# A change to a kernel

A Trainium2 kernel in raw Bass. Each change is traced through the code before it is run; then its result is given, and at the end why.

## The inputs

From the reference program:

~~~python
kernel_name = 'mk_cond_resid_d4_seqx_r8_7f0c8b'
~~~

The reference program's inputs, by name, type and shape:

~~~text
x: float32 [32, 32, 256]
itok_B_0_7: int32 [32]
itok_Bx257_0_4111: int32 [32, 257]
itok_B_37_3939: int32 [32]
itok_B_1_198: int32 [32]
itok_B_0_6: int32 [32]
L0_cond_weights: float32 [8, 32, 32]
L1_cond_Wq: float32 [256, 256]
L1_cond_Wk: float32 [128, 256]
L1_cond_Wv: float32 [128, 256]
L1_cond_Wo: float32 [256, 256]
L1_cond_q_norm_scale: float32 [32]
L1_cond_k_norm_scale: float32 [32]
L1_cond_k_blocks: float32 [4112, 4, 16, 32]
L1_cond_v_blocks: float32 [4112, 4, 16, 32]
L2_cond_weights: float32 [200, 32, 32]
L3_cond_W: float32 [256, 256]
L3_cond_A: float32 [8, 16, 256]
L3_cond_Bm: float32 [8, 256, 16]
L3_cond_scalings: float32 [8]
~~~

## The kernel

This version passes the check below.

~~~python
import concourse.bass as bass
from concourse import mybir
from contextlib import ExitStack
F32 = mybir.dt.float32
I32 = mybir.dt.int32
U32 = mybir.dt.uint32
ALU = mybir.AluOpType
ACT = mybir.ActivationFunctionType
AX_X = mybir.AxisListType.X
P = 128
B, T, D = 32, 32, 256
G, HPG, HD = 4, 2, 32
H = G * HPG
BLOCK, NBLK, NPHYS = 16, 257, 4112
WINDOW = 128
SCALE = 256.0 ** -0.5
EPS = 1e-6
NT = B * T // P
BPT = P // T
NS = WINDOW // BLOCK + 3
NW = 3
SP_ = NS * BLOCK
CH = (96, 80)
NU = NW * B
GB = 8
NG = B // GB
PG = 12 * GB
NR = NS * GB
NO = (NS - NW) * GB
KVW = 2 * G * HD
BIG = 1e30
PI = 3.1415925
TWO_PI = (6.28125, 0.0019350051879882812, 3.019916050561733e-07)
MAGIC = 12582912.0
_C = [("ident", 128), ("ones", 128), ("u1", NU), ("j0", NU), ("invf", 16), ("s8", NG + 1), ("b257", NG + 1), ("own", NG), ("t", 1),
      ("j1", NT), ("aid", 1), ("halfpi", 1)]
C_AT, NC_ = {}, 0
for _n, _w in _C:
    C_AT[_n] = (NC_, _w)
    NC_ += _w
_I = [("kvtok", NT), ("kvrow", NG + 1), ("kvb", B), ("subj", NT), ("cond", NT), ("adapt", B), ("row", NT)]
I_AT, NI_ = {}, 0
for _n, _w in _I:
    I_AT[_n] = (NI_, _w)
    NI_ += _w
NPOS = NT + NG + 1 + B
NMASK = WINDOW // BLOCK + 1
NA = BLOCK - 1 + T
HT = NT // 2
MR = 12
PR = 3
def program(nc, x, ints, consts, fdata, table, masks, kv, w0, w2, wqkv, wo, w3, ball, out):
    kv_new = nc.dram_tensor("kv_new", (NU, BLOCK * KVW), F32, kind="Internal").ap()
    v_win = nc.dram_tensor("v_win", (NG, NS, BLOCK, GB, P), F32, kind="Internal").ap()
    x_rows = x.rearrange("(i p) f -> p i f", p=P)
    out_rows = out.rearrange("(i p) f -> p i f", p=P)
    ctx = ExitStack()
    with ctx:
        def sb(name, shape, dt=F32):
            return ctx.enter_context(nc.sbuf_tensor(name, shape, dt))
        def pb(name, shape, dt=F32):
            return ctx.enter_context(nc.psum_tensor(name, shape, dt))
        def sem(name):
            return ctx.enter_context(nc.semaphore(name))
        cst = sb("cst", [P, NC_])
        ii = sb("ii", [P, NI_], I32)
        fd = sb("fd", [P, 65])
        xs = sb("xs", [P, NT, D])
        wqkv_sb = sb("wqkv_sb", [P, 2, 512])
        wo_sb = sb("wo_sb", [P, HPG, D])
        w3_sb = sb("w3_sb", [P, 2, 384])
        ball_sb = sb("ball_sb", [P, D])
        win = sb("win", [PG, NG, BLOCK * KVW])
        KT = sb("KT", [P, 2, GB, NS, BLOCK])
        qT = sb("qT", [P, B, HPG, T])
        mask = sb("mask", [P, MR, SP_])
        w0bd = sb("w0bd", [P, NT, P])
        w2bd = sb("w2bd", [P, NT, P])
        x0T = sb("x0T", [P, NT, 2, P])
        q = sb("q", [P, NT, H * HD])
        kvn = sb("kvn", [P, NT, KVW])
        sq = sb("sq", [P, HT, H * HD])
        yn = sb("yn", [P, HT, H * HD])
        tc_ = sb("tc_", [P, HT, H * HD])
        ts_ = sb("ts_", [P, HT, H * HD])
        st = sb("st", [P, 8, HT * H])
        cosT = sb("cosT", [P, NT, 16])
        sinT = sb("sinT", [P, NT, 16])
        sc1 = sb("sc1", [P, 4, 16])
        CC = sb("CC", [P, NT, 4, 16])
        SS = sb("SS", [P, NT, 4, 16])
        m3 = sb("m3", [P, B])
        ia = sb("ia", [P, 2, NPOS], I32)
        fa = sb("fa", [P, 2, NPOS])
        i0 = sb("i0", [P, NT], I32)
        i2 = sb("i2", [P, NT], I32)
        it = sb("it", [P, NG + 1], I32)
        fr = sb("fr", [P, 4, NG + 1])
        tb = sb("tb", [PG, NG + 1], I32)
        tbf = sb("tbf", [PG, NG + 1])
        tbk = sb("tbk", [PG, NG], I32)
        rep = sb("rep", [NU, 2, NU])
        wr = sb("wr", [P, 2, NU])
        wt = sb("wt", [P, 2, NW, NT])
        iov = sb("iov", [PG, NG], I32)
        isc = sb("isc", [P, NT], I32)
        im = sb("im", [P, B], I32)
        imf = sb("imf", [P, B])
        tk = sb("tk", [P, 8, NT])
        tw = sb("tw", [P, 2, 2, NT])
        tj = sb("tj", [P, NU])
        mx = sb("mx", [P, B, 2])
        nmx = sb("nmx", [P, B, 2])
        ssum = sb("ssum", [P, B, 2])
        rs = sb("rs", [P, B, 2])
        V = sb("V", [CH[0], 2, 2, GB, P])
        own = V[:, :, :, :, :].rearrange("p a c b f -> p (a c b f)")
        scratch = KT[:, :, :, :, :].rearrange("p a b s o -> p (a b s o)")
        m_a, m_b, m_c = (scratch[:, k * NT * NU:(k + 1) * NT * NU].rearrange("p (i u) -> p i u", u=NU)
                         for k in range(3))
        sm = sb("sm", [P, 2, 2, SP_])
        pr = sb("pr", [P, PR, 2, SP_])
        PT = sb("PT", [CH[0], 2, 2, 2, P])
        oT = sb("oT", [P, 2, HPG, P])
        x1 = sb("x1", [P, 2, D])
        x2T = sb("x2T", [P, 2, 2, P])
        xaT = sb("xaT", [P, 2, P])
        res = sb("res", [P, 2, D])
        def C(name):
            a, w = C_AT[name]
            return cst[:, a:a + w]
        def I(name):
            a, w = I_AT[name]
            return ii[:, a:a + w]
        ident = C("ident")
        ps = [pb(f"ps{i}", [P, 512]) for i in range(8)]
        PS_S, PS_P, PS_W, PS_Q, PS_O, PS_X, PS_Y = (0, 1), 2, 3, 4, 5, 6, 7
        names = ("ints consts fdata wqkv wo w3 ball tab pre it rep repp im tbz i0 i2 own tbk row cand pch trig sin rope idx "
                 "w0bd w2bd w3i x0p x0s kvp kve qp qe xtp xte sqs ss rt inv rot qtp qte wp we wev vst "
                 "scp smx nm ex rc pn ptp pte ob oe x1p x1e x2p x2e xap xae yp ye dch").split()
        S = {n: sem("s_" + n) for n in names}
        win_sem = [sem(f"s_win_{i}") for i in range(NG)]
        w0_sem = [sem(f"s_w0_{i}") for i in range(NT)]
        w2_sem = [sem(f"s_w2_{i}") for i in range(NT)]
        ov_sem = [sem(f"s_ov_{i}") for i in range(NG)]
        v_sem = [sem(f"s_v_{i}") for i in range(NG)]
        x_sem = [sem(f"s_x_{i}") for i in range(2)]
        tabown = sem("s_tabown")
        mask_sem = [sem(f"s_mask_{i}") for i in range(MR)]
        sc_sem = sem("s_sc")
        out_sem = [sem(f"s_out_{i}") for i in range(2)]
        block = ctx.enter_context(nc.Block())
        LAG_P, LAG_O = 2, 3
        def tail_tile(n, stage):
            m = n - LAG_O - stage
            return m // BPT if m >= 0 and m % BPT == BPT - 1 and m < B else None
        STEPS = B + LAG_O + 6
        WF = BLOCK // 4
        def window_fill_at(n):
            first = 1 if n < GB else GB - WF
            f = (n // GB + 1) * WF + n % GB - first
            return f if first <= n % GB < first + WF and n < B and f < NG * WF else None
        def window_bank(f):
            return (PS_W, PS_Q, PS_X, PS_Y)[f] if f < WF else PS_W
        X_FIRST = 4
        X_AT = {1: (4, 5, 6, 7)}
        Q_AT = {6: 4, 7: 5, 8: 6, 9: 7}
        def u_row(a, n=NT, m=NU):
            return a.unsqueeze(1).broadcast_to([P, n, m])
        def u_col(a, n=NT, m=NU):
            return a.unsqueeze(2).broadcast_to([P, n, m])
        off_b = fa[:, 1, NT + NG + 1:NPOS]
        def part(n):
            return (G if n < 2 else H), n % 2
        def rope_operands(n):
            nh, half = part(n)
            w, a = nh * HD, 2 if n < 2 else 0
            tiles = slice(HT * half, HT * half + HT)
            def heads(t):
                return t.rearrange("p i (h d) -> p i h d", d=HD)
            def table(t):
                return t[:, tiles, a:a + 2, :].rearrange("p i a d -> p i (a d)").unsqueeze(2)\
                    .broadcast_to([P, HT, nh, HD])
            return (heads((kvn if n < 2 else q)[:, tiles, 0:w]), heads(yn[:, :, 0:w]), heads(tc_[:, :, 0:w]),
                    heads(ts_[:, :, 0:w]), table(CC), table(SS),
                    st[:, 7, 0:nh * HT].rearrange("p (i h) -> p i h", h=nh).unsqueeze(3).broadcast_to([P, HT, nh, HD]))
        @block.sync
        def _(sp):
            sp.dma_start(ii[:, :], ints).then_inc(S["ints"], 16)
            sp.dma_start(cst[:, :], consts).then_inc(S["consts"], 16)
            for half in range(2):
                tiles = slice(HT * half, HT * half + HT)
                sp.dma_start(xs[:, tiles, :], x_rows[:, tiles, :]).then_inc(x_sem[half], 16)
            sp.wait_ge(S["own"], 16)
            sp.dma_start(kv_new, own).then_inc(S["pre"], 16)
            for g in range(NG):
                sp.wait_ge(ov_sem[g], 16)
                rows = win[:, g, :].rearrange("p (o c) -> p o c", c=KVW)[:, :, P:KVW]
                for s in range(NS):
                    sp.dma_start(v_win[g, s].rearrange("o b f -> b o f"), rows[GB * s:GB * s + GB])\
                        .then_inc(S["vst"], 16)
                sp.wait_ge(S["vst"], 16 * NS * (g + 1))
                if g >= 2:
                    sp.wait_ge(S["ob"], GB * (g - 1))
                v_rows = v_win[g].rearrange("s o b f -> (s o) (b f)")
                for c in range(2):
                    sp.dma_start(V[0:CH[c], g % 2, c, :, :].rearrange("p b f -> p (b f)"),
                                 v_rows[c * CH[0]:c * CH[0] + CH[c], :]).then_inc(v_sem[g], 16)
        @block.gpsimd
        def _(pool):
            def gather(dst, src, idx, s, **kw):
                pool.indirect_dma_start(out=dst, out_offset=None, in_=src,
                                        in_offset=bass.IndirectOffsetOnAxis(ap=idx, axis=0), **kw).then_inc(s, 16)
            def load_mask(b):
                if b >= MR:
                    pool.wait_ge(S["smx"], 2 * (b - MR + 1))
                gather(mask[:, b % MR, :], masks, im[:, b:b + 1], mask_sem[b % MR])
            def load_mix(wbd, w, idx, i, sems):
                gather(wbd[:, i, :], w, idx[:, i:i + 1], sems[i])
            def load_table(g):
                gather(tb[:, g:g + 1], table, it[0:PG, g:g + 1], tabown if g == NG else S["tab"],
                       bounds_check=B * NBLK - 1, oob_is_err=False)
            def load_window(g):
                gather(win[:, g, :], kv, tbk[:, g:g + 1], win_sem[g], bounds_check=NPHYS - 1, oob_is_err=False)
            placed = [0]
            def order(ins):
                placed[0] += 1
                ins.then_inc(S["pch"], 1)
                pool.wait_ge(S["pch"], placed[0])
            nc.gpsimd.memset(tb[:, :], 2 * NPHYS).then_inc(S["tbz"], 1)
            pool.wait_ge(S["i0"], 1)
            for i in range(2):
                load_mix(w0bd, w0, i0, i, w0_sem)
            pool.wait_ge(S["it"], 1)
            pool.wait_ge(S["tbz"], 1)
            load_table(NG)
            for i in range(2, 4):
                load_mix(w0bd, w0, i0, i, w0_sem)
            for g in range(NG):
                load_table(g)
            pool.wait_ge(tabown, 16)
            gather(own, kv, tb[:, NG:NG + 1], S["own"], bounds_check=NPHYS - 1, oob_is_err=False)
            for i in range(4, NT):
                load_mix(w0bd, w0, i0, i, w0_sem)
            pool.wait_ge(S["row"], 3)
            order(nc.gpsimd.tensor_tensor(tj[:, :].rearrange("p (k b) -> p k b", k=NW),
                                 C("j0").rearrange("p (k b) -> p k b", k=NW),
                                 off_b.unsqueeze(1).broadcast_to([P, NW, B]), ALU.subtract))
            order(nc.gpsimd.tensor_tensor(m_b[:, :, :], u_row(tj[:, :]), u_col(tk[:, 4, :]), ALU.add))
            nc.gpsimd.tensor_tensor(m_b[:, :, 0:B], m_b[:, :, 0:B], m_c[:, :, 0:B], ALU.mult)\
                .then_inc(S["cand"], 1)
            nc.gpsimd.tensor_tensor(m_b[:, :, 2 * B:NU], m_b[:, :, 2 * B:NU], m_c[:, :, 2 * B:NU], ALU.mult)\
                .then_inc(S["cand"], 1)
            pool.wait_ge(S["im"], 1)
            for b in range(2):
                load_mask(b)
            pool.wait_ge(S["tbk"], 1)
            load_window(0)
            for b in range(2, 4):
                load_mask(b)
            load_window(1)
            for b in range(4, 6):
                load_mask(b)
            pool.wait_ge(S["idx"], 1)
            pool.wait_ge(S["pre"], 16)
            for i in range(NT):
                pool.wait_ge(S["kve"], i + 1)
                pool.wait_ge(S["rot"], i // HT + 1)
                pool.indirect_dma_start(
                    out=kv_new.rearrange("u (o c) -> (u o) c", o=BLOCK),
                    out_offset=bass.IndirectOffsetOnAxis(ap=isc[:, i:i + 1], axis=0),
                    in_=kvn[:, i, :], in_offset=None,
                    bounds_check=NU * BLOCK - 1, oob_is_err=False).then_inc(sc_sem, 16)
            pool.wait_ge(sc_sem, 16 * NT)
            def residual_2(i):
                pool.wait_ge(w2_sem[i], 16)
                nc.gpsimd.tensor_tensor(w2bd[:, i, :], w2bd[:, i, :], ident, ALU.add).then_inc(S["w2bd"], 1)
            def overlay(g):
                pool.wait_ge(win_sem[g], 16)
                gather(win[:, g, :], kv_new, iov[:, g:g + 1], ov_sem[g], bounds_check=NU - 1, oob_is_err=False)
            overlay(0)
            overlay(1)
            raw, y, tc, tsn, cc, ss, inv = rope_operands(3)
            combine = nc.gpsimd.tensor_tensor
            pool.wait_ge(S["qe"], NT)
            pool.wait_ge(S["rot"], 3)
            combine(tc, raw, cc, ALU.mult)
            order(combine(tsn, raw, ss, ALU.mult))
            combine(y[:, :, :, 0:16], tc[:, :, :, 0:16], tsn[:, :, :, 16:32], ALU.subtract)
            order(combine(y[:, :, :, 16:32], tc[:, :, :, 16:32], tsn[:, :, :, 0:16], ALU.add))
            for b in range(6, 8):
                load_mask(b)
            pool.wait_ge(S["inv"], 4)
            combine(raw, y, inv, ALU.mult).then_inc(S["rot"], 1)
            for b in range(8, MR):
                load_mask(b)
            for i in range(4):
                load_mix(w2bd, w2, i2, i, w2_sem)
            pool.wait_ge(v_sem[0], 32)
            load_window(2)
            load_window(3)
            for i in range(4):
                residual_2(i)
            load_mix(w2bd, w2, i2, 4, w2_sem)
            load_mix(w2bd, w2, i2, 5, w2_sem)
            overlay(2)
            for b in range(MR, MR + 4):
                load_mask(b)
            overlay(3)
            load_mix(w2bd, w2, i2, 6, w2_sem)
            load_mix(w2bd, w2, i2, 7, w2_sem)
            for b in range(MR + 4, MR + 6):
                load_mask(b)
            for i in range(4, NT):
                residual_2(i)
            for b in range(MR + 6, B):
                load_mask(b)
        def acopy(dst, src):
            return nc.scalar.activation(dst, src, ACT.Copy)
        def window_out(f, copy):
            g, o = f // WF, 4 * (f % WF)
            engine = nc.scalar if copy is acopy else nc.vector
            engine.wait_ge(S["wp"], f + 1)
            copy(KT[:, g % 2, :, :, o:o + 4].rearrange("p b s o -> p o s b"),
                 ps[window_bank(f)][:, 0:4 * NR].rearrange("p (o s b) -> p o s b", o=4, b=GB))\
                .then_inc(S["we" if copy is acopy else "wev"], 1)
        @block.scalar
        def _(act):
            act.dma_start(wqkv_sb[:, :, :], wqkv).then_inc(S["wqkv"], 16)
            act.dma_start(fd[:, :], fdata).then_inc(S["fdata"], 16)
            act.wait_ge(S["trig"], 1)
            nc.scalar.activation(sinT[:, :, :], sinT[:, :, :], ACT.Sin).then_inc(S["sin"], 1)
            nc.scalar.activation(cosT[:, :, :], cosT[:, :, :], ACT.Sin, bias=C("halfpi"), scale=-1.0)\
                .then_inc(S["sin"], 1)
            act.dma_start(wo_sb[:, :, :], wo).then_inc(S["wo"], 16)
            act.dma_start(w3_sb[:, :, :], w3).then_inc(S["w3"], 16)
            act.dma_start(ball_sb[:, :], ball).then_inc(S["ball"], 16)
            def x0T_out(i):
                act.wait_ge(S["x0p"], i + 1)
                acopy(x0T[:, i, :, :].rearrange("p a b -> p (a b)"), ps[i % 2][:, 0:256]).then_inc(S["x0s"], 1)
            def squares(n):
                nh, half = part(n)
                tiles = slice(HT * half, HT * half + HT)
                if n >= 1:
                    act.wait_ge(S["ss"], n)
                src = kvn if n < 2 else q
                act.wait_ge(S["kve" if n < 2 else "qe"], HT * (half + 1))
                nc.scalar.activation(sq[:, :, 0:nh * HD], src[:, tiles, 0:nh * HD], ACT.Square).then_inc(S["sqs"], 1)
            def root(n):
                nh, _half = part(n)
                act.wait_ge(S["ss"], n + 1)
                nc.scalar.activation(st[:, 1, 0:nh * HT], st[:, 0, 0:nh * HT], ACT.Sqrt).then_inc(S["rt"], 1)
            def q_raw(i):
                act.wait_ge(S["qp"], i + 1)
                acopy(q[:, i, :], ps[4 + i % 2][:, 0:256]).then_inc(S["qe"], 1)
            def x0_out(i):
                act.wait_ge(S["xtp"], i + 1)
                acopy(xs[:, i, :], ps[6 + i % 2][:, 0:256]).then_inc(S["xte"], 1)
            x0T_out(0)
            for i in range(NT):
                if i == HT:
                    x0T_out(i)
                if i + 1 not in (HT, NT):
                    x0T_out(i + 1)
                act.wait_ge(S["kvp"], i + 1)
                acopy(kvn[:, i, :], ps[2 + i % 2][:, 0:KVW]).then_inc(S["kve"], 1)
                if i == HT - 1:
                    squares(0)
                    root(0)
            squares(1)
            for i in range(HT):
                q_raw(i)
            root(1)
            squares(2)
            for i in range(HT, NT):
                q_raw(i)
            root(2)
            squares(3)
            for i in range(X_FIRST):
                x0_out(i)
            for f in (0, 1):
                window_out(f, acopy)
            root(3)
            for n in range(STEPS):
                if (i := tail_tile(n, 5)) is not None:
                    act.wait_ge(S["yp"], i + 1)
                    if i >= 2:
                        act.wait_ge(out_sem[i % 2], 16 * (i // 2))
                    acopy(res[:, i % 2, :], ps[PS_Y][:, 0:256]).then_inc(S["ye"], 1)
                    act.wait_ge(S["ye"], i + 1)
                    act.dma_start(out_rows[:, i, :], res[:, i % 2, :]).then_inc(out_sem[i % 2], 16)
                m = n - LAG_P
                if 0 <= m < B:
                    act.wait_ge(S["ptp"], m + 1)
                    if m >= 2:
                        act.wait_ge(S["ob"], m - 1)
                    for c in range(2):
                        last = acopy(PT[0:CH[c], m % 2, c, :, :].rearrange("p b c -> p (b c)"),
                                     ps[PS_P][0:CH[c], 256 * c:256 * c + 256])
                    last.then_inc(S["pte"], 1)
                for i in X_AT.get(n, ()):
                    x0_out(i)
                if (f := window_fill_at(n)) is not None:
                    window_out(f, acopy)
                if n < B:
                    act.wait_ge(S["nm"], n + 1)
                    if n >= PR:
                        act.wait_ge(S["ptp"], n - PR + 1)
                    for p in range(2):
                        nc.scalar.activation(pr[:, n % PR, p, :], sm[:, n % 2, p, :], ACT.Exp,
                                             bias=nmx[:, n, p:p + 1], scale=SCALE,
                                             accum_out=ssum[:, n, p:p + 1]).then_inc(S["ex"], 1)
            for j in range(2):
                act.wait_ge(out_sem[j], 16 * NT // 2)
        @block.vector
        def _(dve):
            chain = [0]
            def link(ins):
                chain[0] += 1
                ins.then_inc(S["dch"], 1)
                dve.wait_ge(S["dch"], chain[0])
            v = nc.vector
            dve.wait_ge(S["ints"], 16)
            v.scalar_tensor_tensor(out=i0[:, :], in0=I("subj"), scalar=float(P), in1=I("row"), op0=ALU.mult,
                                   op1=ALU.add).then_inc(S["i0"], 1)
            v.scalar_tensor_tensor(out=i2[:, :], in0=I("cond"), scalar=float(P), in1=I("row"), op0=ALU.mult,
                                   op1=ALU.add).then_inc(S["i2"], 1)
            v.tensor_scalar(ia[:, 0, :], ii[:, 0:NPOS], 4, None, ALU.arith_shift_right)
            link(v.tensor_scalar(ia[:, 1, :], ii[:, 0:NPOS], 15, None, ALU.bitwise_and))
            link(v.tensor_copy(fa[:, :, :], ia[:, :, :]))
            slot_row = fa[:, 0, NT:NT + NG + 1]
            slot_b = fa[:, 0, NT + NG + 1:NPOS]
            off_tok = fa[:, 1, 0:NT]
            dve.wait_ge(S["consts"], 16)
            link(v.tensor_tensor(fr[:, 0, :], slot_row, C("s8"), ALU.add))
            link(v.tensor_scalar(fr[:, 0, :], fr[:, 0, :], 0.0, float(NBLK - 1), ALU.max, ALU.min))
            v.tensor_tensor(it[:, :], fr[:, 0, :], C("b257"), ALU.add).then_inc(S["it"], 1)
            ang, red = cosT, SS[:, :, 0, :]
            link(v.tensor_scalar(tk[:, 0, :], I("kvtok"), C("t"), None, ALU.add))
            link(v.tensor_tensor(ang[:, :, :], tk[:, 0, :].unsqueeze(2).broadcast_to([P, NT, 16]),
                                 C("invf").unsqueeze(1).broadcast_to([P, NT, 16]), ALU.mult))
            turns = CC[:, :, 0, :]
            link(v.tensor_scalar(turns, ang[:, :, :], 1.0 / 6.283185307179586, MAGIC, ALU.mult, ALU.add))
            link(v.tensor_scalar(turns, turns, MAGIC, None, ALU.subtract))
            src = ang[:, :, :]
            for piece in TWO_PI:
                link(v.scalar_tensor_tensor(out=red, in0=turns, scalar=-piece, in1=src,
                                            op0=ALU.mult, op1=ALU.add))
                src = red
            link(v.tensor_scalar(red, red, PI, -PI, ALU.min, ALU.max))
            v.tensor_copy(sinT[:, :, :], red)
            v.scalar_tensor_tensor(out=cosT[:, :, :], in0=red, scalar=-1.0, in1=red,
                                   op0=ALU.mult, op1=ALU.max).then_inc(S["trig"], 1)
            link(v.tensor_scalar(imf[:, :], slot_b, float(NMASK - 1), float(NA), ALU.min, ALU.mult))
            v.scalar_tensor_tensor(out=im[:, :], in0=off_b, scalar=C("t"), in1=imf[:, :],
                                   op0=ALU.add, op1=ALU.add).then_inc(S["im"], 1)
            def mixing(wbd, sems, i, name):
                dve.wait_ge(sems[i], 16)
                v.tensor_tensor(wbd[:, i, :], wbd[:, i, :], ident, ALU.add).then_inc(S[name], 1)
            for i in range(HT):
                mixing(w0bd, w0_sem, i, "w0bd")
            link(v.tensor_scalar(tk[:, 1, :], off_tok, C("t"), None, ALU.add))
            v.tensor_scalar(tk[:, 2, :], tk[:, 1, :], 15.5, None, ALU.is_gt)
            link(v.tensor_scalar(tk[:, 3, :], tk[:, 1, :], 31.5, None, ALU.is_gt))
            link(v.tensor_tensor(tk[:, 4, :], tk[:, 2, :], tk[:, 3, :], ALU.add))
            v.scalar_tensor_tensor(out=tk[:, 4, :], in0=tk[:, 4, :], scalar=-16.0, in1=tk[:, 1, :],
                                   op0=ALU.mult, op1=ALU.add).then_inc(S["row"], 1)
            dve.wait_ge(S["row"], 1)
            off_row, o_col = u_row(off_b, NT, B), u_col(tk[:, 4, :], NT, B)
            v.tensor_tensor(m_c[:, :, 0:B], o_col, off_row, ALU.is_ge).then_inc(S["row"], 1)
            v.tensor_tensor(m_c[:, :, 2 * B:NU], o_col, off_row, ALU.is_lt).then_inc(S["row"], 1)
            dve.wait_ge(S["fdata"], 16)
            link(v.tensor_scalar(sc1[:, :, :].rearrange("p a b -> p (a b)"), fd[:, 0:64], 1.0, None, ALU.add))
            v.tensor_scalar(m3[:, :], I("adapt"), C("aid"), fd[:, 64:65], ALU.is_equal, ALU.mult)
            dve.wait_ge(S["sin"], 2)
            for dst, src in ((CC, cosT), (SS, sinT)):
                ins = v.tensor_tensor(dst[:, :, :, :], src[:, :, :].unsqueeze(2).broadcast_to([P, NT, 4, 16]),
                                      sc1[:, :, :].unsqueeze(1).broadcast_to([P, NT, 4, 16]), ALU.mult)
            link(ins)
            def rope(n, stages=range(6)):
                raw, y, tc, tsn, cc, ss, inv = rope_operands(n)
                nh, _half = part(n)
                s = [st[:, k, 0:nh * HT] for k in range(8)]
                for stage in stages:
                    if stage == 0:
                        dve.wait_ge(S["sqs"], n + 1)
                        link(v.tensor_reduce(s[2].rearrange("p (i h) -> p i h", h=nh), sq[:, :, 0:nh * HD].rearrange("p i (h d) -> p i h d", d=HD), AX_X,
                                             ALU.add))
                        v.tensor_scalar(s[0], s[2], 1.0 / HD, EPS, ALU.mult, ALU.add).then_inc(S["ss"], 1)
                    elif stage == 1:
                        v.tensor_tensor(tc, raw, cc, ALU.mult)
                    elif stage == 2:
                        link(v.tensor_tensor(tsn, raw, ss, ALU.mult))
                    elif stage == 3:
                        v.tensor_tensor(y[:, :, :, 0:16], tc[:, :, :, 0:16], tsn[:, :, :, 16:32], ALU.subtract)
                        v.tensor_tensor(y[:, :, :, 16:32], tc[:, :, :, 16:32], tsn[:, :, :, 0:16], ALU.add)
                    elif stage == 4:
                        dve.wait_ge(S["rt"], n + 1)
                        link(v.reciprocal(s[3], s[1]))
                        link(v.tensor_tensor(s[4], s[3], s[3], ALU.mult))
                        link(v.tensor_tensor(s[5], s[4], s[0], ALU.mult))
                        link(v.tensor_scalar(s[6], s[5], -0.5, 1.5, ALU.mult, ALU.add))
                        v.tensor_tensor(s[7], s[3], s[6], ALU.mult).then_inc(S["inv"], 1)
                        if n < 3:
                            dve.wait_ge(S["inv"], n + 1)
                    else:
                        v.tensor_tensor(raw, y, inv, ALU.mult).then_inc(S["rot"], 1)
            def spread(k, src):
                v.tensor_scalar(rep[:, k, :], ident[0:NU, 0:NU], src, None, ALU.mult).then_inc(S["rep"], 1)
            def spread_out(k):
                dve.wait_ge(S["repp"], k + 1)
                link(v.tensor_copy(wr[:, k, :], ps[7][:, P * k:P * k + NU]))
            dve.wait_ge(tabown, 16)
            dve.wait_ge(S["tab"], 16 * NG)
            link(v.tensor_copy(tbf[:, :], tb[:, :]))
            v.tensor_tensor(tbk[:, :], tbf[:, 0:NG], C("own")[0:PG], ALU.add).then_inc(S["tbk"], 1)
            spread(0, tbf[:, NG:NG + 1])
            spread_out(0)
            link(v.tensor_tensor(m_a[0:PG, 0:NG + 1, :], u_row(wr[:, 0, :], NG + 1)[0:PG], tbf[:, :].unsqueeze(2)
                                 .broadcast_to([PG, NG + 1, NU]), ALU.is_equal))
            link(v.tensor_tensor(m_a[0:PG, 0:NG + 1, :], m_a[0:PG, 0:NG + 1, :], u_row(C("u1"), NG + 1)[0:PG],
                                 ALU.mult))
            link(v.tensor_reduce(fr[0:PG, 1, :], m_a[0:PG, 0:NG + 1, :], AX_X, ALU.max))
            spread(1, fr[0:PG, 1, NG:NG + 1])
            link(v.tensor_scalar(fr[0:PG, 2, :], fr[0:PG, 1, :], 0.5, 4096.0, ALU.is_lt, ALU.mult))
            v.scalar_tensor_tensor(out=iov[:, :], in0=fr[0:PG, 1, 0:NG], scalar=-1.0, in1=fr[0:PG, 2, 0:NG],
                                   op0=ALU.add, op1=ALU.add)
            rope(0, range(4))
            for i in range(HT, NT):
                mixing(w0bd, w0_sem, i, "w0bd")
            rope(0, range(4, 6))
            spread_out(1)
            for j in range(BPT):
                quarter = slice(32 * j, 32 * j + 32)
                ins = v.tensor_copy(wt[quarter, :, :, :],
                                    wr[quarter, :, :].rearrange("p a (k i j) -> p a k i j", k=NW, j=BPT)[:, :, :, :, j])
            link(ins)
            v.tensor_tensor(tw[:, 0, :, :], wt[:, :, 1, :], wt[:, :, 0, :], ALU.subtract)
            link(v.tensor_tensor(tw[:, 1, :, :], wt[:, :, 2, :], wt[:, :, 1, :], ALU.subtract))
            v.tensor_tensor(tw[:, 0, :, :], tw[:, 0, :, :], u_row(tk[:, 2, :], 2, NT), ALU.mult)
            link(v.tensor_tensor(tw[:, 1, :, :], tw[:, 1, :, :], u_row(tk[:, 3, :], 2, NT), ALU.mult))
            link(v.tensor_tensor(tw[:, 0, :, :], tw[:, 0, :, :], tw[:, 1, :, :], ALU.add))
            link(v.tensor_tensor(tw[:, 0, :, :], tw[:, 0, :, :], wt[:, :, 0, :], ALU.add))
            blk_tok, rep_tok = tw[:, 0, 0, :], tw[:, 0, 1, :]
            dve.wait_ge(S["cand"], 2)
            link(v.tensor_tensor(m_a[:, :, :], u_row(wr[:, 0, :]), u_col(blk_tok), ALU.is_equal))
            link(v.tensor_tensor(m_b[:, :, :], m_b[:, :, :], m_a[:, :, :], ALU.mult))
            link(v.tensor_reduce(tk[:, 5, :], m_b[:, :, :], AX_X, ALU.max))
            link(v.tensor_tensor(tk[:, 6, :], tk[:, 5, :], C("j1"), ALU.is_gt))
            link(v.scalar_tensor_tensor(out=tk[:, 7, :], in0=rep_tok, scalar=float(BLOCK), in1=tk[:, 4, :],
                                        op0=ALU.mult, op1=ALU.add))
            link(v.scalar_tensor_tensor(out=tk[:, 7, :], in0=tk[:, 6, :], scalar=65536.0, in1=tk[:, 7, :],
                                        op0=ALU.mult, op1=ALU.add))
            v.tensor_scalar(isc[:, :], tk[:, 7, :], -float(BLOCK), None, ALU.add).then_inc(S["idx"], 1)
            def q_out(i, bank):
                dve.wait_ge(S["qtp"], i + 1)
                v.tensor_copy(qT[:, BPT * i:BPT * i + BPT, :, :].rearrange("p b h t -> p h b t"),
                              ps[bank][:, 0:256].rearrange("p (h b t) -> p h b t", h=HPG, b=BPT))\
                    .then_inc(S["qte"], 1)
            for n in range(1, 3):
                rope(n)
            for i in range(HT):
                q_out(i, i % 2)
            rope(3, range(1))
            for f in (2, 3):
                window_out(f, v.tensor_copy)
            dve.wait_ge(S["w3"], 16)
            for c in range(2):
                v.tensor_tensor(w3_sb[:, c, c * P:(c + 1) * P], w3_sb[:, c, c * P:(c + 1) * P], ident, ALU.add)\
                    .then_inc(S["w3i"], 1)
            for n in range(STEPS):
                if (i := tail_tile(n, 1)) is not None:
                    dve.wait_ge(S["ob"], BPT * (i + 1))
                    v.tensor_copy(oT[:, i % 2, :, :].rearrange("p h (b t) -> p b h t", b=BPT),
                                  ps[PS_O][:, 0:256].rearrange("p (b h t) -> p b h t", b=BPT, h=HPG))\
                        .then_inc(S["oe"], 1)
                if (i := tail_tile(n, 2)) is not None:
                    dve.wait_ge(S["x1p"], i + 1)
                    v.tensor_tensor(x1[:, i % 2, :], ps[PS_X][:, 0:256], xs[:, i, :], ALU.add).then_inc(S["x1e"], 1)
                if (i := tail_tile(n, 3)) is not None:
                    dve.wait_ge(S["x2p"], i + 1)
                    v.tensor_copy(x2T[:, i % 2, :, :].rearrange("p a b -> p (a b)"), ps[PS_X][:, 256:512])\
                        .then_inc(S["x2e"], 1)
                if (i := tail_tile(n, 4)) is not None:
                    dve.wait_ge(S["xap"], i + 1)
                    v.tensor_tensor(xaT[:, i % 2, :].rearrange("p (b t) -> p b t", b=BPT),
                                    ps[PS_X][:, 0:P].rearrange("p (b t) -> p b t", b=BPT),
                                    m3[:, BPT * i:BPT * i + BPT].unsqueeze(2).broadcast_to([P, BPT, T]),
                                    ALU.mult).then_inc(S["xae"], 1)
                if n < B:
                    dve.wait_ge(S["scp"], n + 1)
                    dve.wait_ge(mask_sem[n % MR], 16 * (n // MR + 1))
                    if n >= 2:
                        dve.wait_ge(S["ex"], 2 * (n - 1))
                    for p in range(2):
                        v.tensor_tensor_reduce(
                            out=sm[:, n % 2, p, :], in0=ps[PS_S[p]][:, 0:SP_], in1=mask[:, n % MR, :],
                            scale=1.0, scalar=-3e38, op0=ALU.add, op1=ALU.max, accum_out=mx[:, n, p:p + 1])\
                            .then_inc(S["smx"], 1)
                    dve.wait_ge(S["smx"], 2 * (n + 1))
                    v.tensor_scalar(nmx[:, n, :], mx[:, n, :], -SCALE, None, ALU.mult).then_inc(S["nm"], 1)
                m = n - 1
                if 0 <= m < B:
                    dve.wait_ge(S["ex"], 2 * (m + 1))
                    v.reciprocal(rs[:, m, :], ssum[:, m, :]).then_inc(S["rc"], 1)
                    dve.wait_ge(S["rc"], m + 1)
                    v.tensor_tensor(pr[:, m % PR, :, :], pr[:, m % PR, :, :],
                                    rs[:, m, :].unsqueeze(2).broadcast_to([P, 2, SP_]), ALU.mult)\
                        .then_inc(S["pn"], 1)
                if n == 0:
                    rope(3, [4])
                if n in Q_AT:
                    q_out(Q_AT[n], PS_Q)
        @block.tensor
        def _(pe):
            mm = nc.tensor.matmul
            pe.wait_ge(S["consts"], 16)
            def replicate(k):
                pe.wait_ge(S["rep"], k + 1)
                mm(ps[7][:, P * k:P * k + NU], C("ones")[0:NU, :], rep[:, k, :], start=True, stop=True)\
                    .then_inc(S["repp"], 1)
            def x0(i):
                if i % HT == 0:
                    pe.wait_ge(x_sem[i // HT], 16)
                pe.wait_ge(S["w0bd"], i + 1)
                if i >= 2:
                    pe.wait_ge(S["x0s"], i - 1)
                for c in range(2):
                    last = mm(ps[i % 2][:, c * P:(c + 1) * P], xs[:, i, c * P:(c + 1) * P], w0bd[:, i, :],
                              start=True, stop=True)
                last.then_inc(S["x0p"], 1)
            def project(i, bank, cols, done):
                for c in range(2):
                    last = mm(ps[bank][:, 0:256], x0T[:, i, c, :], wqkv_sb[:, c, cols:cols + 256], start=(c == 0),
                              stop=(c == 1))
                last.then_inc(S[done], 1)
            x0(0)
            pe.wait_ge(S["wqkv"], 16)
            for i in range(NT):
                if i == HT:
                    x0(i)
                if i + 1 not in (HT, NT):
                    x0(i + 1)
                pe.wait_ge(S["x0s"], i + 1)
                if i >= 2:
                    pe.wait_ge(S["kve"], i - 1)
                project(i, 2 + i % 2, 256, "kvp")
                if i == 1:
                    replicate(0)
                if i == HT - 1:
                    replicate(1)
            for i in range(NT):
                if i >= 2:
                    pe.wait_ge(S["qe"], i - 1)
                project(i, 4 + i % 2, 0, "qp")
            def q_transpose(i, bank):
                pe.wait_ge(S["rot"], 3 + i // HT)
                for h in range(HPG):
                    last = nc.tensor.transpose(ps[bank][:, h * P:(h + 1) * P], q[:, i, h * P:(h + 1) * P], ident)
                last.then_inc(S["qtp"], 1)
            for i in range(HT):
                if i >= 2:
                    pe.wait_ge(S["qte"], i - 1)
                q_transpose(i, i % 2)
            def residual(i):
                if i == 1:
                    pe.wait_ge(S["idx"], 1)
                if i >= 2:
                    pe.wait_ge(S["xte"], i - 1)
                mm(ps[6 + i % 2][:, 0:256], w0bd[:, i, :], xs[:, i, :], start=True, stop=True).then_inc(S["xtp"], 1)
            for i in range(X_FIRST):
                residual(i)
            def window_fill(f):
                g, o = f // WF, 4 * (f % WF)
                if f % WF == 0:
                    pe.wait_ge(ov_sem[g], 16)
                if f in (2, 3):
                    pe.wait_ge(S["xte"], X_FIRST)
                if f >= WF:
                    pe.wait_ge(S["we"], max(1, f - 2))
                for k in range(4):
                    last = nc.tensor.transpose(ps[window_bank(f)][:, k * NR:(k + 1) * NR],
                                               win[0:NR, g, (o + k) * KVW:(o + k) * KVW + P], ident[0:NR, 0:NR])
                last.then_inc(S["wp"], 1)
            pe.wait_ge(S["qe"], NT)
            for f in range(WF):
                window_fill(f)
            pe.wait_ge(S["qte"], HT)
            def scores(b):
                if b % GB == 0:
                    pe.wait_ge(S["we"], WF * (b // GB + 1) - 2)
                    if b == 0:
                        pe.wait_ge(S["wev"], 2)
                if b == BPT * HT:
                    pe.wait_ge(S["qte"], NT)
                if b >= 1:
                    pe.wait_ge(S["smx"], 2 * b)
                for g in range(G):
                    rows = slice(32 * g, 32 * g + 32)
                    last = mm(ps[PS_S[g // 2]][64 * (g % 2):64 * (g % 2) + 64, 0:SP_],
                              qT[rows, b, :, :].rearrange("p h t -> p (h t)"),
                              KT[rows, b // GB % 2, b % GB, :, :].rearrange("p s o -> p (s o)"), start=True, stop=True)
                last.then_inc(S["scp"], 1)
            def p_transpose(b):
                pe.wait_ge(S["pn"], b + 1)
                if b >= 1:
                    pe.wait_ge(S["pte"], b)
                for c in range(2):
                    for p in range(2):
                        last = nc.tensor.transpose(ps[PS_P][0:CH[c], (2 * c + p) * P:(2 * c + p + 1) * P],
                                                   pr[:, b % PR, p, c * CH[0]:c * CH[0] + CH[c]], ident)
                last.then_inc(S["ptp"], 1)
            def pv(b):
                pe.wait_ge(S["pte"], b + 1)
                if b % GB == 0:
                    pe.wait_ge(v_sem[b // GB], 32)
                j = b % BPT
                if j == 0 and b >= BPT:
                    pe.wait_ge(S["oe"], b // BPT)
                for g in range(G):
                    for c in range(2):
                        last = mm(ps[PS_O][32 * g:32 * g + 32, 64 * j:64 * j + 64],
                                  V[0:CH[c], b // GB % 2, c, b % GB, 32 * g:32 * g + 32],
                                  PT[0:CH[c], b % 2, c, g // 2, 64 * (g % 2):64 * (g % 2) + 64],
                                  start=(c == 0), stop=(c == 1))
                last.then_inc(S["ob"], 1)
            def tail_x1(i):
                if i == 0:
                    pe.wait_ge(S["wo"], 16)
                pe.wait_ge(S["oe"], i + 1)
                if i >= 1:
                    pe.wait_ge(S["xae"], i)
                for h in range(HPG):
                    last = mm(ps[PS_X][:, 0:256], oT[:, i % 2, h, :], wo_sb[:, h, :], start=(h == 0),
                              stop=(h == HPG - 1))
                last.then_inc(S["x1p"], 1)
            def tail_x2(i):
                pe.wait_ge(S["x1e"], i + 1)
                pe.wait_ge(S["w2bd"], i + 1)
                for c in range(2):
                    last = mm(ps[PS_X][:, 256 + c * P:256 + (c + 1) * P], x1[:, i % 2, c * P:(c + 1) * P],
                              w2bd[:, i, :], start=True, stop=True)
                last.then_inc(S["x2p"], 1)
            def tail_xa(i):
                if i == 0:
                    pe.wait_ge(S["w3i"], 2)
                pe.wait_ge(S["x2e"], i + 1)
                for c in range(2):
                    last = mm(ps[PS_X][:, 0:P], w3_sb[:, c, 256:384], x2T[:, i % 2, c, :], start=(c == 0),
                              stop=(c == 1))
                last.then_inc(S["xap"], 1)
                if i >= 1:
                    pe.wait_ge(S["ye"], i)
                for c in range(2):
                    mm(ps[PS_Y][:, 0:256], x2T[:, i % 2, c, :], w3_sb[:, c, 0:256], start=(c == 0), stop=False)
            def tail_y(i):
                if i == 0:
                    pe.wait_ge(S["ball"], 16)
                pe.wait_ge(S["xae"], i + 1)
                mm(ps[PS_Y][:, 0:256], xaT[:, i % 2, :], ball_sb[:, :], start=False, stop=True)\
                    .then_inc(S["yp"], 1)
            for n in range(STEPS):
                if n < B:
                    scores(n)
                if 0 <= n - LAG_P < B:
                    p_transpose(n - LAG_P)
                for i in X_AT.get(n, ()):
                    residual(i)
                if (f := window_fill_at(n)) is not None:
                    window_fill(f)
                if n in Q_AT:
                    if n - 1 in Q_AT:
                        pe.wait_ge(S["qte"], Q_AT[n])
                    q_transpose(Q_AT[n], PS_Q)
                for stage, tail in ((1, tail_x1), (2, tail_x2), (3, tail_xa), (4, tail_y)):
                    if (i := tail_tile(n, stage)) is not None:
                        tail(i)
                if 0 <= n - LAG_O < B:
                    pv(n - LAG_O)
def _constants(np):
    p = np.arange(P)
    c = np.zeros((P, NC_), np.float32)
    def put(name, a):
        o, w = C_AT[name]
        c[:, o:o + w] = a
    put("ident", np.eye(P))
    u = np.arange(NU)
    put("ones", 1.0)
    put("u1", u + 1)
    put("j0", T * (u % B) + BLOCK * (u // B) + 1)
    half = HD // 2
    put("invf", np.float32(1.0) / np.float32(10000.0) ** (np.arange(half, dtype=np.float32) / np.float32(half)))
    slot = np.repeat((p // GB)[:, None], NG + 1, axis=1)
    slot[:, NG] = NS - NW + p // B
    batch = GB * np.arange(NG + 1)[None, :] + (p % GB)[:, None]
    batch[:, NG] = p % B
    put("s8", slot - WINDOW // BLOCK)
    put("b257", NBLK * batch + 65536 * (slot >= NS))
    put("own", 2 * NPHYS * ((p >= NO) & (p < NR))[:, None])
    put("t", (p % T)[:, None])
    put("j1", P * np.arange(NT)[None, :] + p[:, None] + 1)
    put("aid", (p // 16)[:, None])
    put("halfpi", np.pi / 2)
    return c
def _masks(np):
    s, a, rel = np.ogrid[0:NMASK, 0:NA, 0:SP_]
    seen = (rel > a) & (rel <= a + WINDOW) & (rel >= WINDOW - BLOCK * s)
    return np.where(seen, 0.0, -BIG).astype(np.float32).reshape(NMASK * NA, SP_)
def kernel(**inputs):
    import numpy as np
    import concourse.bacc as bacc
    from concourse.bass_utils import run_bass_kernel_spmd as run
    a = {k: np.asarray(v) for k, v in inputs.items()}
    def tok(v):
        return np.repeat(v.reshape(NT, BPT).T, T, axis=0)
    def row(v):
        return np.broadcast_to(v[None, :], (P, B))
    kvl = a["itok_B_37_3939"].astype(np.int32)
    ints = np.concatenate([tok(kvl), np.tile(kvl.reshape(NG, GB).T, (P // GB, 1)),
                           np.tile(kvl, BPT)[:, None], row(kvl),
                           tok(a["itok_B_0_7"].astype(np.int32)),
                           tok(a["itok_B_1_198"].astype(np.int32)), row(a["itok_B_0_6"].astype(np.int32)),
                           np.repeat(np.arange(P, dtype=np.int32)[:, None], NT, axis=1)], axis=1)
    kvc = np.empty((NPHYS, BLOCK, 2, G, HD), np.float32)
    kvc[:, :, 0] = a["L1_cond_k_blocks"].transpose(0, 2, 1, 3)
    kvc[:, :, 1] = a["L1_cond_v_blocks"].transpose(0, 2, 1, 3)
    fdata = np.concatenate([np.broadcast_to(a["L1_cond_q_norm_scale"][None, :], (P, HD)),
                            np.broadcast_to(a["L1_cond_k_norm_scale"][None, :], (P, HD)),
                            np.repeat(a["L3_cond_scalings"], 16)[:, None]], axis=1)
    def blocks(w):
        wide = np.zeros((w.shape[0], BPT, HD, BPT, HD), np.float32)
        for j in range(BPT):
            wide[:, j, :, j, :] = w
        return wide.reshape(-1, P)
    def split(w):
        return w.reshape(2, P, -1).transpose(1, 0, 2)
    wq = a["L1_cond_Wq"].reshape(G, HPG, HD, D).transpose(1, 0, 2, 3).reshape(H * HD, D)
    wqkv = split(np.concatenate([wq, a["L1_cond_Wk"], a["L1_cond_Wv"]], axis=0).T)
    wo = a["L1_cond_Wo"].T.reshape(G, HPG, HD, D).transpose(0, 2, 1, 3).reshape(P, HPG, D)
    w3 = split(np.concatenate([a["L3_cond_W"].T, a["L3_cond_A"].reshape(P, D).T], axis=1))
    arrays = {
        "x": a["x"].reshape(B * T, D), "ints": ints, "consts": _constants(np), "fdata": fdata,
        "table": a["itok_Bx257_0_4111"].astype(np.int32).reshape(B * NBLK, 1),
        "kv": kvc.reshape(NPHYS, BLOCK * KVW),
        "w0": blocks(a["L0_cond_weights"]), "w2": blocks(a["L2_cond_weights"]), "masks": _masks(np),
        "wqkv": wqkv, "wo": wo, "w3": w3,
        "ball": a["L3_cond_Bm"].transpose(0, 2, 1).reshape(P, D),
    }
    arrays = {k: np.ascontiguousarray(v) for k, v in arrays.items()}
    nc = bacc.Bacc("TRN2", target_bir_lowering=False, num_devices=1)
    aps = {k: nc.dram_tensor(k, v.shape, mybir.dt.from_np(v.dtype), kind="ExternalInput").ap()
           for k, v in arrays.items()}
    out = nc.dram_tensor("out", (B * T, D), F32, kind="ExternalOutput").ap()
    program(nc, aps["x"], aps["ints"], aps["consts"], aps["fdata"], aps["table"], aps["masks"], aps["kv"], aps["w0"], aps["w2"],
            aps["wqkv"], aps["wo"], aps["w3"], aps["ball"], out)
    r = run(nc, [arrays], core_ids=[0])
    return np.asarray(r.results[0]["out"]).reshape(B, T, D)
~~~

## The check

Each version is built for the chip and then run in the instruction-level simulator with its race detector on. The run must end, and the outputs must be finite and agree with the reference within bounds. A version can fail by a data race, a semaphore race, a deadlock, NaN or inf, wrong values, a read of memory that it has not written, or a refusal by the build. The simulator fills memory that was never written with NaN and refuses most reads of bytes that still belong to an earlier tile.

## Change 1, to the kernel above

~~~diff
--- before.py
+++ after.py
@@ -162,9 +162,9 @@
             return f if first <= n % GB < first + WF and n < B and f < NG * WF else None
         def window_bank(f):
             return (PS_W, PS_Q, PS_X, PS_Y)[f] if f < WF else PS_W
-        X_FIRST = 4
-        X_AT = {1: (4, 5, 6, 7)}
-        Q_AT = {6: 4, 7: 5, 8: 6, 9: 7}
+        X_FIRST = 6
+        X_AT = {2: (6, 7)}
+        Q_AT = {2: ((4, PS_Q), (5, PS_X), (6, PS_Y), (7, PS_O))}
         def u_row(a, n=NT, m=NU):
             return a.unsqueeze(1).broadcast_to([P, n, m])
         def u_col(a, n=NT, m=NU):
@@ -525,10 +525,10 @@
             link(v.tensor_scalar(fr[0:PG, 2, :], fr[0:PG, 1, :], 0.5, 4096.0, ALU.is_lt, ALU.mult))
             v.scalar_tensor_tensor(out=iov[:, :], in0=fr[0:PG, 1, 0:NG], scalar=-1.0, in1=fr[0:PG, 2, 0:NG],
                                    op0=ALU.add, op1=ALU.add)
-            rope(0, range(4))
+            rope(0, range(1))
             for i in range(HT, NT):
                 mixing(w0bd, w0_sem, i, "w0bd")
-            rope(0, range(4, 6))
+            rope(0, range(1, 6))
             spread_out(1)
             for j in range(BPT):
                 quarter = slice(32 * j, 32 * j + 32)
@@ -609,8 +609,8 @@
                         .then_inc(S["pn"], 1)
                 if n == 0:
                     rope(3, [4])
-                if n in Q_AT:
-                    q_out(Q_AT[n], PS_Q)
+                for i, bank in Q_AT.get(n, ()):
+                    q_out(i, bank)
         @block.tensor
         def _(pe):
             mm = nc.tensor.matmul
@@ -655,6 +655,8 @@
                 project(i, 4 + i % 2, 0, "qp")
             def q_transpose(i, bank):
                 pe.wait_ge(S["rot"], 3 + i // HT)
+                if i == HT:
+                    pe.wait_ge(S["xte"], NT)
                 for h in range(HPG):
                     last = nc.tensor.transpose(ps[bank][:, h * P:(h + 1) * P], q[:, i, h * P:(h + 1) * P], ident)
                 last.then_inc(S["qtp"], 1)
@@ -715,8 +717,8 @@
                 if b % GB == 0:
                     pe.wait_ge(v_sem[b // GB], 32)
                 j = b % BPT
-                if j == 0 and b >= BPT:
-                    pe.wait_ge(S["oe"], b // BPT)
+                if j == 0:
+                    pe.wait_ge(*((S["oe"], b // BPT) if b else (S["qte"], NT)))
                 for g in range(G):
                     for c in range(2):
                         last = mm(ps[PS_O][32 * g:32 * g + 32, 64 * j:64 * j + 64],
@@ -768,10 +770,8 @@
                     residual(i)
                 if (f := window_fill_at(n)) is not None:
                     window_fill(f)
-                if n in Q_AT:
-                    if n - 1 in Q_AT:
-                        pe.wait_ge(S["qte"], Q_AT[n])
-                    q_transpose(Q_AT[n], PS_Q)
+                for i, bank in Q_AT.get(n, ()):
+                    q_transpose(i, bank)
                 for stage, tail in ((1, tail_x1), (2, tail_x2), (3, tail_xa), (4, tail_y)):
                     if (i := tail_tile(n, stage)) is not None:
                         tail(i)
~~~

### Trace

1. The hunks in diff order.
- Constants: `X_FIRST` 4→6; `X_AT` becomes `{2: (6, 7)}`. `Q_AT` becomes one list at n=2, tiles 4..7 in banks `PS_Q`=4, `PS_X`=6, `PS_Y`=7, `PS_O`=5.
- Vector, `rope(0)`: stages 1-3 move behind the four `mixing` calls for tiles 4..7. This touches `tc_`, `ts_`, `yn`, `kvn`, `w0bd`.
- Vector loop: `q_out(i, bank)` runs four times at n=2 (semaphores `qtp`, `qte`).
- `q_transpose`: new wait `xte >= NT` (8) at i=4.
- `pv`: for b=0 a new wait `qte >= 8`; for b=4, 8, ... still `oe >= b//4`.
- Tensor loop: four `q_transpose` calls in a row, and the wait `qte >= Q_AT[n]` is gone.

2. Pre-loop residuals. PE runs `residual(0..5)` on banks 6, 7, 6, 7, 6, 7. From i=2 each waits `xte >= i-1`: residual(4) waits for 3 and residual(5) for 4, the evacuations of tiles 2 and 3 from the same banks. ScalarE runs `for i in range(X_FIRST): x0_out(i)`, six trips, so `xte` reaches 6 before the loop. `w0bd` tiles 4 and 5 were already awaited by `x0(i)` on PE. `xs[:, i, :]` is overwritten only after `xtp >= i+1`, that is, after the matmul reading it.

3. Do the window fills meet a residual in banks 6 and 7? Fills 2 and 3 do `if f in (2, 3): pe.wait_ge(S["xte"], X_FIRST)`, now 6. ScalarE reaches 6 without needing either fill: its `window_out(0)` and `(1)` come after. Before `x0_out` it needs only `ss` 3, from `rope(2)`. VectorE's `window_out(2)`, `(3)` wait `wp` 3 and 4, after its `rope(3, range(1))`, whose `sqs` 4 ScalarE gives before `x0_out`. No cycle here.

4. Residuals 6 and 7 at n=2. Their banks held fills 2 and 3, read by VectorE. `scores(0)` waited `wev >= 2`, so those reads are over. Residual(6) waits `xte >= 5` and residual(7) `xte >= 6`, both met before the loop. ScalarE at n=2 waits `ptp >= 1`; PE's `p_transpose(0)` precedes the residuals. Then `x0_out(6)` and `x0_out(7)` raise `xte` to 8. Next `window_out(5)` waits `wp >= 6`, and `window_fill(5)` precedes the q transposes on PE. Fill 5 waits `we >= 3`, which `window_out(4)` gives at ScalarE's n=1.

5. Is each of the four banks free for q transposes?
- Bank 4: the q projections were drained by `qe >= NT` before the fills; fill 1 was drained by `we >= 2` in `scores(0)`.
- Bank 6: residual 6, drained by `xte >= 8`.
- Bank 7: residual 7, the same wait. `replicate` results there were read before `idx`, which residual(1) awaited.
- Bank 5: the last use was odd q projections, drained by `qe >= NT`.
ScalarE works in bank 2 and bank 3 otherwise, so no neighbour shares a bank. Since each tile has its own bank, the removed `qte` wait protected only the reuse of bank 4, which no longer happens.

6. Does `rot >= 4` at n=2 deadlock? The fourth `rot` is GpSimd's `combine(raw, y, inv, ...)`, behind `inv >= 4`. VectorE gives that at n=0 by `rope(3, [4])`, behind `rt >= 4` from `root(3)`, issued before ScalarE's loop. GpSimd's earlier steps are scatters, overlays 0 and 1, `qe`, `rot >= 3` and masks 6 and 7, which have no `smx` wait because b < 12. None waits on a loop step of PE. Besides that `rt >= 4`, VectorE's n=0 needs from the other engines `scp` 1 and mask 0 only. The chain is open.

7. VectorE at n=2: it waits `scp` 3 (given by PE before its q transposes), then `ex` 2, then for m=1 `ex` 4, from ScalarE's n=1. `pn` 2 follows, then `q_out(4..7)` waits `qtp` 5..8. PE at n=2 needs `pn` 1 for `p_transpose(0)` and `smx` 4 for `scores(2)`, both from VectorE's n=1. It needs nothing behind VectorE's `q_out`. ScalarE's n=2 needs `nm` 3, issued before `q_out`. PE at n=3 needs `smx` 6 and `pn` 2, also before. So no ring.

8. Bank 5 at `pv(0)`, n=3. VectorE reads tile 7 from it; `pe.wait_ge(*((S["oe"], b // BPT) if b else (S["qte"], NT)))` yields `qte >= 8` for b=0. `qte` has only VectorE increments: four early, four at n=2. At b=4 it is `oe >= 1`, at b=28 `oe >= 7`, as before. `pv` opens each quadrant and closes its two-matmul group before another opens, so bits left by a transpose are cleared by `start`.

9. Banks 6 and 7 in the tail: first `tail_x1(0)` at n=7 and `tail_xa(0)` at n=9. PE passed `qte >= 8` at n=3, so tiles 5 and 6 are read out. `xs` for the VectorE addition is ordered through `x1p`, since PE passed `xte >= 8`.

10. `qT` tiles 4..7 cover batches 16..31. `scores` at n=3..15 read batches below 16, and `scores(16)` waits `qte >= NT`. Disjoint, then ordered. The `q` operand is written by GpSimd for tiles 4..7 before `rot` 4.

11. Moved `rope(0)` stages. Stage 0 still waits `sqs >= 1`, which follows `kve >= 4`, so `raw` is present when stage 1 reads it later. `mixing` touches only `w0bd` and waits `w0_sem[4..7]`; GpSimd issues those gathers after `tabown` and the `own` gather, before `row >= 3`, and neither depends on `rope(0)`. ScalarE may meanwhile copy into `kvn` tiles 4..7; stages 1-5 use tiles 0..3.
Could `y` be stale at stage 5? The Trainium skill warns that the pipeline drain does not make a same-engine read after write safe. Stage 2 is linked before stage 3 reads. Between stage 3 and stage 5 come four linked instructions and `inv >= 1`. VectorE is a strict FIFO, so these lie behind the `y` writes, the same sequence as `rope(1)`.

12. Shapes and builder. `Q_AT.get(n, ())` yields pairs in both users, and the `PS_*` names are defined before `Q_AT`. Each transpose fills 128 fp32 columns twice, 1024 bytes of a 2048-byte bank. No SBUF is added.

13. Nothing found remains open. The riskiest new access is the tile 7 transpose in bank 5, shared with `pv(0)`, closed by the `qte >= NT` wait for b=0; banks 6 and 7 are closed by `xte >= NT`. The forecast is that the run ends cleanly with the reference values.

Verdict before the run: it passes the check (chance of passing: 92 in 100).

### Result

The version passed the check.

## Why change 1 passed

A near version deadlocked:

~~~text
DeadlockException: Deadlock detected!
simulate(): machine quiescent with 5 timeline(s) still parked — deadlock:
  Core 0: PE waits for DVE, DVE waits for PE.
  Core 0: PE is stuck at I-1984 (EventSemaphore, just before kernel.py:700): s_qte (Sem142) is 7 and must be >= 8. DVE I-1264 (TensorCopy, kernel.py:557) would add 1, but comes 17 instructions after I-1241, where DVE is stuck.
  Core 0: DVE is stuck at I-1241 (EventSemaphore, just before kernel.py:596): s_scp (Sem147) is 16 and must be >= 17. PE I-1988 (Matmult, kernel.py:700) would add 1, but comes 4 instructions after I-1984, where PE is stuck; 15 more instructions would add to it.
[cut]
~~~

From that version to this one (the hunks that bear on the fault; 2 others are left out):

~~~diff
--- before.py
+++ after.py
@@ -163,7 +163,7 @@
         def window_bank(f):
             return (PS_W, PS_Q, PS_X, PS_Y)[f] if f < WF else PS_W
-        X_FIRST = 4
-        X_AT = {1: (4, 5, 6, 7)}
-        Q_AT = {5: 4, 9: 5, 13: 6, 17: 7}
+        X_FIRST = 6
+        X_AT = {2: (6, 7)}
+        Q_AT = {2: ((4, PS_Q), (5, PS_X), (6, PS_Y), (7, PS_O))}
         def u_row(a, n=NT, m=NU):
             return a.unsqueeze(1).broadcast_to([P, n, m])
@@ -610,6 +610,6 @@
                 if n == 0:
                     rope(3, [4])
-                if n in Q_AT:
-                    q_out(Q_AT[n], PS_Q)
+                for i, bank in Q_AT.get(n, ()):
+                    q_out(i, bank)
         @block.tensor
         def _(pe):
@@ -716,6 +718,6 @@
                     pe.wait_ge(v_sem[b // GB], 32)
                 j = b % BPT
-                if j == 0 and b >= BPT:
-                    pe.wait_ge(S["oe"], b // BPT)
+                if j == 0:
+                    pe.wait_ge(*((S["oe"], b // BPT) if b else (S["qte"], NT)))
                 for g in range(G):
                     for c in range(2):
@@ -769,8 +771,6 @@
                 if (f := window_fill_at(n)) is not None:
                     window_fill(f)
-                if n in Q_AT:
-                    if n - 1 in Q_AT:
-                        pe.wait_ge(S["qte"], Q_AT[n])
-                    q_transpose(Q_AT[n], PS_Q)
+                for i, bank in Q_AT.get(n, ()):
+                    q_transpose(i, bank)
                 for stage, tail in ((1, tail_x1), (2, tail_x2), (3, tail_xa), (4, tail_y)):
                     if (i := tail_tile(n, stage)) is not None:
~~~

The place that could most easily have broken is the distance between `q_out` and the waits for all eight tiles. Both VectorE and TensorE are in-order at a semaphore wait, so a wait can only be met by an increment that the other engine reaches without first needing something placed behind that wait. This rule follows from the code and the message.

In the near version `Q_AT = {5: 4, 9: 5, 13: 6, 17: 7}` puts tile 7 at n=17. `scores(16)` runs `pe.wait_ge(S["qte"], NT)` when `b == BPT * HT`, that is, at n=16. The message shows `s_qte` at 7, needing 8. VectorE would give the eighth from its TensorCopy I-1264, but is stuck at I-1241 on `scp` 17, which `scores(16)` itself must give. TensorE's transpose of tile 7 is also placed at n=17.

Here `Q_AT = {2: ((4, PS_Q), (5, PS_X), (6, PS_Y), (7, PS_O))}` puts all four transposes and copies at n=2, so `qte` can reach 8 fourteen steps before `scores(16)`. The new wait of `pv(0)` for `qte` 8 stands at n=3, one step later, and before its copies VectorE's n=2 waits on the other engines only for `scp` 3, `ex` 4 and mask 2; the copies then wait for `qtp` 5 to 8, which TensorE gives at n=2, before `pv(0)`. Four separate banks remove the need for the dropped `qte` wait.

The trace in hindsight. Steps 7 and 8 decided it: VectorE's copies at n=2 depend on nothing behind `pv(0)`, and `qte` gets "four early, four at n=2". Step 10 relies on that count for `scores(16)`, naming the wait but not its distance from the increment.

Step 3 is false in "Before `x0_out` it needs only `ss` 3": ScalarE also waits `qp` up to 8 in `q_raw` and `qe` 8 in `squares(3)`. None of these depends on fill 2 or 3, so its conclusion stands.

The pass settles, for the simulator, the doubts about a wait ring and about banks 4 to 7. It settles nothing about the chip.

To carry over. When transposes and their copies are moved between steps of two engines' parallel loops, compare the step of the last increment on each engine with the step of every wait for the full count, here `scores(16)` and `pv(0)`.
